# A change to a kernel

A Trainium2 kernel in Tile. Each change is traced through the code before it is run; then its result is given, and at the end why.

## The inputs

From the reference program:

~~~python
kernel_name = 'mk_sandwich_d2_jaxref_r8_d8c273'
~~~

The reference program's inputs, by name, type and shape:

~~~text
L0_attn_x: float32 [4, 1024, 128]
L0_attn_time_decay: float32 [128]
L0_attn_time_first: float32 [128]
L0_attn_time_shift: float32 [1, 1, 128]
L0_attn_Wk: float32 [128, 128]
L0_attn_Wv: float32 [128, 128]
L0_attn_Wr: float32 [128, 128]
L0_attn_Wck: float32 [512, 128]
L0_attn_Wcv: float32 [128, 512]
L0_attn_Wcr: float32 [128, 128]
L0_attn_ln1_w: float32 [128]
L0_attn_ln1_b: float32 [128]
L0_attn_ln2_w: float32 [128]
L0_attn_ln2_b: float32 [128]
L0_ffn_w_gate: float32 [16, 128]
L0_ffn_w1_e: float32 [16, 64, 128]
L0_ffn_w3_e: float32 [16, 64, 128]
L0_ffn_w2_e: float32 [16, 128, 64]
L0_ffn_w1_s: float32 [128, 128]
L0_ffn_w3_s: float32 [128, 128]
L0_ffn_w2_s: float32 [128, 128]
L1_attn_Wq: float32 [128, 128]
L1_attn_Wk: float32 [128, 128]
L1_attn_Wv: float32 [128, 128]
L1_attn_Wbeta: float32 [128, 32]
L1_attn_bbeta: float32 [32]
L1_attn_Wo: float32 [128, 128]
L1_attn_bo: float32 [128]
L1_attn_ln_gamma: float32 [128]
L1_attn_ln_beta: float32 [128]
L1_ffn_attn_norm_w: float32 [128]
L1_ffn_ffn_norm_w: float32 [128]
L1_ffn_wq: float32 [128, 128]
L1_ffn_wk: float32 [32, 128]
L1_ffn_wv: float32 [32, 128]
L1_ffn_wo: float32 [128, 128]
L1_ffn_gate_w: float32 [8, 128]
L1_ffn_expert_w: float32 [8, 128, 128]
~~~

## The kernel

This version passes the check below.

~~~python
from collections import deque
from contextlib import ExitStack
import numpy as np
import concourse.bass as bass
import concourse.tile as tile
from concourse import mybir
from concourse.masks import make_causal_mask, make_identity
from concourse._compat import with_exitstack
FP = mybir.dt.float32
BF = mybir.dt.bfloat16
AF = mybir.ActivationFunctionType
ALU = mybir.AluOpType
AX = mybir.AxisListType
PSUM = bass.MemoryType.PSUM
P = 128
NB = 4
T = 1024
CH = 512
NH = T // CH
NBLK = T // P
MASKED = -1.0e30
VECS = [
    "time_first", "time_shift", "ln1_w", "ln1_b", "ln2_w", "ln2_b", "bo", "ln_gamma",
    "ln_beta", "attn_norm_w", "ffn_norm_w", "bbeta0", "bbeta1",
]
VI = {n: i for i, n in enumerate(VECS)}
def r3(ap, a):
    return ap.rearrange("p (a b) -> p a b", a=a)
@with_exitstack
def sandwich(ctx: ExitStack, tc: tile.TileContext, x, vecs, cmats, rope, wa, wb, wc, wd, out):
    nc = tc.nc
    const = ctx.enter_context(tc.tile_pool(name="const", bufs=1))
    dram = ctx.enter_context(tc.tile_pool(name="dram", bufs=2, space=bass.MemoryType.DRAM))
    for_a, for_b = ExitStack(), ExitStack()
    pa = for_a.enter_context(tc.tile_pool(name="pa", bufs=1, side="left"))
    pb = for_b.enter_context(tc.tile_pool(name="pb", bufs=1, side="right"))
    nc.scalar.preload_act_table_set("natural_log_exp_and_others")
    cm = const.tile([P, 3 * P + 64], FP, name="cm")
    nc.sync.dma_start(out=cm, in_=cmats)
    center, mean, selden = (cm[:, i * P : (i + 1) * P] for i in range(3))
    into = r3(cm[:, 3 * P :], 2)
    vt = const.tile([P, len(VECS)], FP, name="vt")
    nc.sync.dma_start(out=vt, in_=vecs)
    def vec(name):
        i = VI[name]
        return vt[:, i : i + 1]
    xT = [const.tile([P, T], FP, name=f"xT{b}") for b in range(NB)]
    means = const.tile([P, NB, NBLK], FP, name="means")
    xtok = {}
    def load_x(b, h):
        xt = pa.tile([P, 4, P], FP, tag="xtok", name="xtok", bufs=2)
        nc.sync.dma_start(out=xt, in_=x[b, h * CH : (h + 1) * CH, :].rearrange("(n p) c -> p n c", p=P))
        xtok[b, h] = xt
    load_x(0, 0)
    wat = pa.tile([P, 12, P], FP, name="wat", bufs=1)
    nc.sync.dma_start(out=wat, in_=wa.rearrange("p (a b) -> p a b", a=12))
    load_x(0, 1)
    wbt = pb.tile([P, 3 * 1024 + 3 * 128 + 16], FP, name="wbt")
    nc.sync.dma_start(out=wbt, in_=wb)
    wct = const.tile([P, 4 * P + 32], FP, name="wct", bufs=1)
    nc.sync.dma_start(out=wct, in_=wc)
    ident = const.tile([P, P], FP, name="ident")
    make_identity(nc, ident)
    def filled(val, name):
        t = const.tile([P, 1], FP, name=name)
        nc.gpsimd.memset(t, val)
        return t
    one = filled(1.0, "one")
    eps5 = filled(1e-5, "eps5")
    eps6 = filled(1e-6, "eps6")
    eps10 = filled(1e-10, "eps10")
    eps11 = filled(1e-11, "eps11")
    class Room:
        def __init__(self, pool, stage, bufs, sbuf=None, own=""):
            self.pool, self.stage, self.bufs, self.sbuf, self.own = pool, stage, bufs, sbuf, own
        def __call__(self, shape, name, dt=FP):
            return self.pool.tile(shape, dt, tag="mm" + self.stage, name=name, bufs=self.bufs)
        def scratch(self, tag, shape=(P, CH), bufs=2):
            return self.sbuf.tile(list(shape), FP, tag=tag + self.own, name=tag, bufs=bufs)
    def chunk(h):
        return slice(h * CH, (h + 1) * CH)
    def rstd(var, eps, scale=1.0, to=None):
        r = var if to is None else to
        nc.scalar.activation(r, var, AF.Ln, bias=eps, scale=scale)
        nc.scalar.activation(r, r, AF.Exp, scale=-0.5)
        return r
    def mean_square(pp, src, bias=0.0):
        sq = pp.scratch("rs")
        nc.scalar.activation(sq, src, AF.Square, bias=bias)
        return project(pp, mean, sq, "ln_v")
    def sigmoid(dst, src, plus=0.0):
        nc.vector.tensor_scalar(dst, src, plus, -41.0, ALU.add, ALU.max)
        nc.scalar.activation(dst, dst, AF.Exp, scale=-1.0)
        nc.scalar.activation(dst, dst, AF.Ln, bias=one)
        nc.scalar.activation(dst, dst, AF.Exp, scale=-1.0)
    def project(pp, lhsT, rhs, name):
        ps = pp([P, CH], name)
        nc.tensor.matmul(ps, lhsT=lhsT, rhs=rhs, start=True, stop=True)
        return ps
    def topk(vals, nb, n_e, k, restart, pool):
        v8 = pool.tile([P, nb, 8], FP, name="v8")
        for n in range(nb):
            nc.vector.max(out=v8[:, n, :], in_=vals[:, n, :])
        shape = [P, nb, n_e]
        thr = v8[:, :, k - 1 : k].to_broadcast(shape)
        sel = pool.tile(shape, FP, name="sel")
        nc.vector.tensor_tensor(sel, vals, thr, op=ALU.is_gt)
        eq = pool.tile(shape, FP, name="eq")
        nc.vector.tensor_tensor(eq, vals, thr, op=ALU.is_equal)
        left = pool.tile([P, nb, 1], FP, name="left")
        nc.vector.tensor_reduce(left, sel, AX.X, ALU.add)
        nc.vector.tensor_scalar(left, left, -1.0, float(k), ALU.mult, ALU.add)
        nth = pool.tile(shape, FP, name="nth")
        flat = "p n e -> p (n e)"
        nc.vector.tensor_tensor_scan(
            nth.rearrange(flat), restart.rearrange(flat), eq.rearrange(flat), 0.0,
            op0=ALU.mult, op1=ALU.add,
        )
        nc.vector.tensor_tensor(nth, nth, left.to_broadcast(shape), op=ALU.is_le)
        nc.vector.tensor_mul(eq, eq, nth)
        nc.vector.tensor_add(sel, sel, eq)
        return sel
    def restarts(nb, n_e, pool, name):
        t = pool.tile([P, nb, n_e], FP, name=name, bufs=1)
        nc.gpsimd.memset(t, 1.0)
        nc.gpsimd.memset(t[:, :, 0:1], 0.0)
        return t
    def normalized(w, nb, n_e, plus, pool):
        s = pool.tile([P, nb, 1], FP, name="wsum")
        nc.vector.tensor_reduce(s, w, AX.X, ALU.add)
        if plus:
            nc.vector.tensor_scalar_add(s, s, plus)
        nc.vector.reciprocal(s, s)
        nc.vector.tensor_mul(w, w, s.to_broadcast([P, nb, n_e]))
    nfirst = const.tile([P, 1], FP, name="nfirst")
    nc.gpsimd.tensor_scalar_mul(nfirst, vec("time_first"), -1.0)
    def stage_a(b, pp):
        own = pp.own
        ts = vec("time_shift")
        def buf(tag, shape=(P, CH), bufs=1):
            return pa.tile(list(shape), FP, tag=tag + own, name=tag, bufs=bufs)
        x1 = buf("x1", (P, T))
        h2 = buf("h2", (P, T + 1))
        carry = buf("carry", (P, 4), 2)
        nc.gpsimd.tensor_copy(carry[:, 0:1], ts)
        nc.gpsimd.memset(carry[:, 1:2], 0.0)
        nc.gpsimd.memset(carry[:, 2:3], 1.0)
        nc.gpsimd.memset(carry[:, 3:4], 0.0)
        def chained(tag, which):
            t = buf(tag, (P, CH + 1))
            nc.gpsimd.tensor_copy(t[:, 0:1], carry[:, which : which + 1])
            return t
        def keep(t, which, h):
            if h + 1 < NH:
                nc.gpsimd.tensor_copy(carry[:, which : which + 1], t[:, CH : CH + 1])
        def sigmoid_steps(dst, src, plus=0.0):
            nc.vector.tensor_scalar(dst, src, plus, -41.0, ALU.add, ALU.max)
            yield
            nc.scalar.activation(dst, dst, AF.Exp, scale=-1.0)
            nc.scalar.activation(dst, dst, AF.Ln, bias=one)
            nc.scalar.activation(dst, dst, AF.Exp, scale=-1.0)
            yield
        for h in range(NH):
            c = chunk(h)
            if (b, h) not in xtok:
                load_x(b, h)
            xt = xtok[b, h]
            at = means[:, b, h * 4 : h * 4 + 4]
            nc.vector.tensor_reduce(at, xt, AX.X, ALU.add)
            nc.vector.tensor_scalar_mul(at, at, 1.0 / P)
            nc.gpsimd.tensor_sub(xt, xt, at.unsqueeze(2).to_broadcast([P, 4, P]))
            yield
            pt = pp([P, CH], "x_t")
            for j in range(4):
                nc.tensor.transpose(pt[:, j * P : (j + 1) * P], xt[:, j, :], ident)
            nc.scalar.copy(xT[b][:, c], pt)
            yield
            var = mean_square(pp, xT[b][:, c])
            yield
            rs = rstd(var, eps5, to=pp.scratch("rs"))
            both = rstd(var, eps10, scale=1.0 + 1e-5)
            yield
            nc.gpsimd.tensor_mul(x1[:, c], xT[b][:, c], rs)
            hs = chained("hs", 0)
            nc.vector.scalar_tensor_tensor(
                hs[:, 1:], xT[b][:, c], vec("ln1_w"), both, op0=ALU.mult, op1=ALU.mult
            )
            nc.vector.tensor_scalar_add(hs[:, 1:], hs[:, 1:], vec("ln1_b"))
            keep(hs, 0, h)
            yield
            xxx = buf("xxx")
            nc.gpsimd.tensor_sub(xxx, hs[:, 1:], hs[:, :CH])
            nc.vector.scalar_tensor_tensor(xxx, xxx, ts, hs[:, 1:], op0=ALU.mult, op1=ALU.add)
            yield
            k, v, r = buf("k"), buf("v"), buf("r")
            nc.scalar.copy(k, project(pp, wat[:, 0, :], xxx, "k_ps"))
            nc.vector.tensor_copy(v, project(pp, wat[:, 1, :], xxx, "v_ps"))
            yield
            later_r = sigmoid_steps(r, project(pp, wat[:, 2, :], xxx, "r_ps"))
            mx = chained("mx", 1)
            nc.vector.tensor_tensor_scan(mx[:, 1:], k, k, mx[:, 0:1], op0=ALU.max, op1=ALU.max)
            keep(mx, 1, h)
            yield
            next(later_r)
            d = buf("d")
            nc.gpsimd.tensor_sub(d, mx[:, :CH], mx[:, 1:])
            nc.scalar.activation(d, d, AF.Exp)
            ss = chained("ss", 2)
            nc.gpsimd.tensor_sub(ss[:, 1:], k, mx[:, 1:])
            nc.scalar.activation(ss[:, 1:], ss[:, 1:], AF.Exp)
            yield
            nc.vector.tensor_tensor_scan(ss[:, 1:], d, ss[:, 1:], ss[:, 0:1], op0=ALU.mult, op1=ALU.add)
            keep(ss, 2, h)
            yield from later_r
            nc.scalar.activation(d, ss[:, :CH], AF.Ln)
            yield
            nc.vector.tensor_add(d, d, mx[:, :CH])
            nc.vector.tensor_sub(d, d, k)
            yield
            e1, e2 = mx[:, :CH], k
            nc.vector.tensor_scalar_min(e1, d, 0.0)
            nc.scalar.activation(e1, e1, AF.Exp)
            nc.vector.tensor_scalar_max(e2, d, 0.0)
            nc.scalar.activation(e2, e2, AF.Exp, scale=-1.0)
            yield
            nc.vector.tensor_mul(e2, e2, v)
            aa = chained("aa", 3)
            nc.vector.tensor_tensor_scan(aa[:, 1:], e1, e2, aa[:, 0:1], op0=ALU.mult, op1=ALU.add)
            keep(aa, 3, h)
            yield
            yield from sigmoid_steps(d, d, nfirst)
            o = xxx
            nc.gpsimd.tensor_sub(o, aa[:, :CH], v)
            nc.vector.tensor_mul(o, o, d)
            yield
            nc.gpsimd.tensor_add(o, o, v)
            nc.vector.tensor_mul(o, o, r)
            yield
            nc.gpsimd.tensor_add(x1[:, c], x1[:, c], o)
            yield
            pc_ = project(pp, center, x1[:, c], "ln_c")
            var = mean_square(pp, pc_)
            yield
            rs = rstd(var, eps5, to=pp.scratch("rs"))
            yield
            now = h2[:, 1 + h * CH : 1 + (h + 1) * CH]
            nc.vector.scalar_tensor_tensor(now, pc_, vec("ln2_w"), rs, op0=ALU.mult, op1=ALU.mult)
            nc.vector.tensor_scalar_add(now, now, vec("ln2_b"))
            yield
        nc.gpsimd.tensor_copy(h2[:, 0:1], h2[:, T : T + 1])
        for h in range(NH):
            c = chunk(h)
            now = h2[:, 1 + h * CH : 1 + (h + 1) * CH]
            xx2 = buf("xxx")
            nc.gpsimd.tensor_sub(xx2, h2[:, c], now)
            nc.vector.scalar_tensor_tensor(xx2, xx2, ts, now, op0=ALU.mult, op1=ALU.add)
            yield
            rc = buf("r")
            later_r = sigmoid_steps(rc, project(pp, wat[:, 11, :], xx2, "rc_ps"))
            next(later_r)
            kcs = []
            for j in range(4):
                kc = pa.tile([P, CH], FP, tag="kc", name="kc", bufs=4)
                nc.scalar.activation(kc, project(pp, wat[:, 3 + j, :], xx2, "kc_ps"), AF.Relu)
                nc.scalar.activation(kc, kc, AF.Square)
                kcs.append(kc)
            pv = pp([P, CH], "vv_ps")
            for j in range(4):
                nc.tensor.matmul(pv, lhsT=wat[:, 7 + j, :], rhs=kcs[j], start=(j == 0), stop=(j == 3))
            yield
            yield from later_r
            nc.vector.tensor_mul(rc, pv, rc)
            nc.gpsimd.tensor_add(rc, rc, x1[:, c])
            yield
            pc_ = project(pp, center, rc, "ln_c")
            var = mean_square(pp, pc_)
            yield
            rs = rstd(var, eps5, to=pp.scratch("rs"))
            yield
            nc.vector.tensor_mul(rc, pc_, rs)
            nc.gpsimd.tensor_add(xT[b][:, c], xT[b][:, c], rc)
            yield
    tri = pb.tile([P, 4, 4], FP, name="tri")
    nc.gpsimd.memset(tri, 0.0)
    for g in range(1, 4):
        nc.gpsimd.memset(tri[:, g, :g], 1.0)
    restart16 = restarts(NBLK, 16, pb, "restart16")
    w1 = r3(wbt[:, 0:1024], 8)
    w3 = r3(wbt[:, 1024:2048], 8)
    w2 = r3(wbt[:, 2048:3072], 8)
    w1s, w3s, w2s = (wbt[:, 3072 + i * P : 3072 + (i + 1) * P] for i in range(3))
    wgate = wbt[:, 3456:3472]
    def centered(w3d, n, pool, name):
        m = pool.tile([P, n, 1], FP, name=name, bufs=1)
        nc.vector.tensor_reduce(m, w3d, AX.X, ALU.add)
        nc.vector.tensor_scalar_mul(m, m, 1.0 / P)
        nc.gpsimd.tensor_sub(w3d, w3d, m.to_broadcast([P, n, P]))
    centered(w2, 8, pb, "w2mean")
    centered(w2s.unsqueeze(1), 1, pb, "w2smean")
    ready_b = {}
    def gates_b(b, pp):
        n1 = []
        ready_b[b] = n1, dram.tile([16, 8, T], FP, tag="rows", name="rows")
        for h in range(NH):
            var = mean_square(pp, xT[b][:, chunk(h)])
            yield
            rs = rstd(var, eps5)
            n1.append(pb.tile([P, CH], FP, tag="n1", name="n1", bufs=3))
            nc.vector.tensor_mul(n1[h], xT[b][:, chunk(h)], rs)
            yield
        pg = pp([P, NBLK, 16], "gate_ps")
        for n in range(NBLK):
            nc.tensor.matmul(
                pg[:, n, :], lhsT=n1[n // 4][:, n % 4 * P : (n % 4 + 1) * P], rhs=wgate, start=True, stop=True
            )
        yield
        s = pb.tile([P, NBLK, 16], FP, name="s")
        nc.vector.tensor_scalar_max(s, pg, -87.0)
        nc.scalar.activation(s, s, AF.Exp, scale=-1.0)
        nc.vector.tensor_scalar_add(s, s, 1.0)
        nc.vector.reciprocal(s, s)
        pairs = s.rearrange("p n (a b) -> p (n a) b", b=2)
        hi = pb.tile([P, NBLK * 4, 2], FP, name="hi")
        lo = pb.tile([P, NBLK * 4, 2], FP, name="lo")
        flat = "p a b -> p (a b)"
        nc.vector.tensor_max(hi.rearrange(flat), pairs[:, :, 0], pairs[:, :, 1])
        nc.vector.tensor_tensor(lo.rearrange(flat), pairs[:, :, 0], pairs[:, :, 1], op=ALU.min)
        best = pb.tile([P, NBLK * 4], FP, name="best")
        nc.vector.tensor_max(best, hi[:, :, 0], hi[:, :, 1])
        second = pb.tile([P, NBLK * 4], FP, name="second")
        nc.vector.tensor_tensor(second, hi[:, :, 0], hi[:, :, 1], op=ALU.min)
        other = pb.tile([P, NBLK * 4], FP, name="other")
        nc.vector.tensor_max(other, lo[:, :, 0], lo[:, :, 1])
        nc.vector.tensor_max(second, second, other)
        nc.vector.tensor_add(best, best, second)
        shape = [P, NBLK, 4, 4]
        mine = r3(best, NBLK).unsqueeze(3).to_broadcast(shape)
        theirs = r3(best, NBLK).unsqueeze(2).to_broadcast(shape)
        gt = pb.tile(shape, FP, name="gt")
        nc.vector.tensor_tensor(gt, theirs, mine, op=ALU.is_gt)
        ge = pb.tile(shape, FP, name="ge")
        nc.vector.tensor_tensor(ge, theirs, mine, op=ALU.is_equal)
        nc.vector.tensor_mul(ge, ge, tri.unsqueeze(1).to_broadcast(shape))
        nc.vector.tensor_add(gt, gt, ge)
        allowed = pb.tile([P, NBLK, 4], FP, name="allowed")
        nc.vector.tensor_reduce(allowed, gt, AX.X, ALU.add)
        nc.vector.tensor_single_scalar(allowed, allowed, 2.0, op=ALU.is_lt)
        masked = pb.tile([P, NBLK, 16], FP, name="masked")
        m4 = masked.rearrange("p n (g e) -> p n g e", g=4)
        a4 = allowed.unsqueeze(3).to_broadcast(shape)
        nc.vector.tensor_mul(m4, s.rearrange("p n (g e) -> p n g e", g=4), a4)
        sel = topk(masked, NBLK, 16, 4, restart16, pb)
        nc.vector.tensor_mul(sel, sel, s)
        normalized(sel, NBLK, 16, 1e-6, pb)
        yield
        for h in range(NH):
            pt = pp([16, CH], "comb_ps")
            for j in range(4):
                nc.tensor.transpose(pt[:, j * P : (j + 1) * P], sel[:, h * 4 + j, :], ident)
            comb = pb.tile([16, CH], FP, tag="comb", name="comb")
            nc.scalar.copy(comb, pt)
            nc.sync.dma_start(
                out=ready_b[b][1][:, :, chunk(h)], in_=comb.unsqueeze(1).to_broadcast([16, 8, CH])
            )
            yield
    def stage_b(b, pp):
        n1, rows = ready_b.pop(b)
        pairs_of = rows.rearrange("(c e) k t -> c (e k) t", e=2)
        for h in range(NH):
            c = chunk(h)
            py = pp([P, CH], "y_ps")
            hid = []
            def add_up(last):
                w, a = hid.pop(0)
                nc.tensor.matmul(py, lhsT=w, rhs=a, start=(w is w2s), stop=last)
            for j in [8, 0, 1, 2, 3, 4, 5, 6, 7]:
                shared = j == 8
                pgate = project(pp, w1s if shared else w1[:, j, :], n1[h], "g_ps")
                pup = project(pp, w3s if shared else w3[:, j, :], n1[h], "u_ps")
                a = pb.tile([P, CH], FP, tag="hid", name="hid", bufs=4)
                nc.vector.tensor_scalar_max(a, pgate, -41.0)
                g = pb.tile([P, CH], FP, tag="g", name="g", bufs=2)
                nc.scalar.activation(g, a, AF.Exp, scale=-1.0)
                nc.scalar.activation(g, g, AF.Ln, bias=one)
                nc.scalar.activation(g, g, AF.Exp, scale=-1.0)
                nc.vector.tensor_mul(a, pup, a)
                if not shared:
                    gate = pb.tile([P, CH], FP, tag="gate", name="gate", bufs=3)
                    nc.sync.dma_start(out=gate, in_=pairs_of[j][:, c].unsqueeze(1).to_broadcast([16, 8, CH]))
                    nc.gpsimd.tensor_mul(a, a, gate)
                nc.vector.tensor_mul(a, a, g)
                hid.append((w2s if shared else w2[:, j, :], a))
                if len(hid) > 2:
                    add_up(False)
                yield
            add_up(False)
            add_up(True)
            rs = rstd(mean_square(pp, py), eps5, to=pp.scratch("rs"))
            nc.vector.tensor_mul(rs, py, rs)
            nc.gpsimd.tensor_add(xT[b][:, c], xT[b][:, c], rs)
            yield
    wqk = [wct[:, i * P : (i + 1) * P] for i in range(2)]
    wv_c, wo_c = wct[:, 2 * P : 3 * P], wct[:, 3 * P : 4 * P]
    wbeta = wct[:, 4 * P :].rearrange("p (h c) -> p h c", c=2)
    wrot = const.tile([P, 2, P], FP, name="wrot", bufs=1)
    for i in range(2):
        src = wqk[i].rearrange("p (h a d) -> p h a d", a=2, d=4)
        dst = wrot[:, i, :].rearrange("p (h a d) -> p h a d", a=2, d=4)
        nc.gpsimd.tensor_copy(dst[:, :, 0, :], src[:, :, 1, :])
        nc.gpsimd.tensor_copy(dst[:, :, 1, :], src[:, :, 0, :])
    wbrep = const.tile([P, 2, P], FP, name="wbrep", bufs=1)
    for c in range(2):
        nc.gpsimd.tensor_copy(
            wbrep[:, c, :].rearrange("p (h d) -> p h d", d=8),
            wbeta[:, :, c : c + 1].to_broadcast([P, 16, 8]),
        )
    centered(wo_c.unsqueeze(1), 1, const, "womean")
    gcenter = const.tile([P, P], FP, name="gcenter", bufs=1)
    nc.vector.tensor_scalar_mul(gcenter, center, vec("ln_gamma"))
    less = const.tile([P, 2], FP, name="less", bufs=1)
    with tc.tile_pool(name="pp0", bufs=1, space=PSUM) as pp0:
        for i, name in enumerate(("bo", "ln_beta")):
            ps = pp0.tile([P, 1], FP, name="less_ps", bufs=1)
            nc.tensor.matmul(ps, lhsT=center, rhs=vec(name), start=True, stop=True)
            nc.vector.tensor_copy(less[:, i : i + 1], ps)
    bo_c, beta_c = less[:, 0:1], less[:, 1:2]
    rope3 = rope.rearrange("p (a t) -> p a t", a=2)
    LAG = 8
    def wait_for_it():
        for _ in range(LAG):
            yield
    def mean_square_steps(pp, src):
        sq = pp.scratch("rs")
        nc.scalar.activation(sq, src, AF.Square)
        yield
        ps = project(pp, mean, sq, "ln_v")
        yield
        return ps
    def stage_c(b, pp, banks=None):
        own = {"n": 0}
        def state(i):
            if banks is None:
                return pc.tile([P, CH], FP, tag=f"st{i}", name=f"st{i}")
            tags = ["qs", "st0", "qs", "st1", "qs", "beta0", "qs", "st0", "qs", "st1", "beta1", "phi0"]
            tag = tags[own["n"] % len(tags)]
            own["n"] += 1
            return pc.tile([P, CH], FP, tag=tag, name=f"st{i}", bufs={"qs": 5, "st0": 2, "st1": 2}.get(tag, 1))
        behind_c = pc.tile([P, 2, 9], FP, tag="behind_c", name="behind_c")
        for h in range(NH):
            c = chunk(h)
            n2 = pc.tile([P, CH], FP, tag="n2", name="n2", bufs=1)
            if banks is None:
                phi = [pc.tile([P, CH], FP, tag=f"phi{i}", name=f"phi{i}", bufs=1) for i in range(2)]
                beta = [pc.tile([P, CH], FP, tag=f"beta{i}", name=f"beta{i}", bufs=1) for i in range(2)]
            else:
                phi = [
                    banks.tile([P, CH], FP, tag="q", name="q_phi"),
                    pc.tile([P, CH], FP, tag="phi1", name="phi1", bufs=1),
                ]
                beta = [banks.tile([P, CH], FP, tag=f"beta{i}", name=f"beta{i}_ps") for i in range(2)]
            turn = pc.tile([P, 2, CH], FP, tag="turn", name="turn", bufs=1)
            nc.sync.dma_start(out=turn, in_=rope3[:, :, c])
            var = yield from mean_square_steps(pp, xT[b][:, c])
            rs = rstd(var, eps5)
            yield
            nc.vector.tensor_mul(n2, xT[b][:, c], rs)
            yield
            pv = project(pp, wv_c, n2, "v_ps")
            yield
            v = pc.tile([P, CH], FP, tag="o", name="v")
            nc.scalar.copy(v, pv)
            yield
            rows = dram.tile([P, CH], FP, tag="v", name="v_rows")
            nc.sync.dma_start(out=rows, in_=v)
            by_e = rows.rearrange("(h e) t -> e h t", e=8)
            for i in range(2):
                straight = project(pp, wqk[i], n2, "qk_ps")
                yield
                u = pc.tile([P, CH], FP, tag="u", name="u", bufs=1)
                w = pc.tile([P, CH], FP, tag="w", name="w", bufs=1)
                nc.vector.tensor_mul(u, straight, turn[:, 0, :])
                turned = project(pp, wrot[:, i, :], n2, "rot_ps")
                yield
                nc.vector.tensor_mul(w, turned, turn[:, 1, :])
                if banks is None:
                    pbt = project(pp, wbrep[:, i, :], n2, "beta_ps")
                else:
                    pbt = beta[i]
                    nc.tensor.matmul(pbt, lhsT=wbrep[:, i, :], rhs=n2, start=True, stop=True)
                yield
                nc.gpsimd.tensor_add(u, u, w)
                nc.vector.tensor_scalar(beta[i], pbt, vec(f"bbeta{i}"), -41.0, ALU.add, ALU.max)
                yield
                nc.vector.tensor_scalar_min(w, u, 0.0)
                nc.scalar.activation(beta[i], beta[i], AF.Exp, scale=-1.0)
                nc.scalar.activation(beta[i], beta[i], AF.Ln, bias=one)
                yield
                nc.scalar.activation(w, w, AF.Exp)
                nc.scalar.activation(beta[i], beta[i], AF.Exp, scale=-1.0)
                yield
                nc.vector.scalar_tensor_tensor(phi[i], u, 0.0, w, op0=ALU.max, op1=ALU.add)
                nc.vector.tensor_scalar(beta[i], beta[i], 0.001, 0.999, ALU.max, ALU.min)
                yield
            q, k = phi
            order = [8, 0, 1, 2, 3, 4, 5, 6, 7]
            values, kvs, sts, sums_e = {}, {8: k}, {}, {}
            def fetch(e):
                values[e] = pc.tile([P, CH], FP, tag="vrep", name="vrep", bufs=3)
                nc.sync.dma_start(out=values[e], in_=by_e[e].unsqueeze(1).to_broadcast([16, 8, CH]))
            def keyed(e):
                kvs[e] = pc.tile([P, CH], FP, tag="kv", name="kv")
                nc.gpsimd.tensor_mul(kvs[e], values.pop(e), k)
            def scan(e, i):
                if i == 0:
                    sts[e] = [state(m) for m in range(2)]
                before = behind_c[:, i, e : e + 1]
                nc.vector.tensor_tensor_scan(
                    sts[e][i], beta[i], kvs[e], before if h else 0.0, op0=ALU.mult, op1=ALU.add,
                )
            def add(e):
                s0, s1 = sts.pop(e)
                if h + 1 < NH:
                    for i, st in enumerate((s0, s1)):
                        nc.scalar.copy(behind_c[:, i, e : e + 1], st[:, CH - 1 : CH])
                if banks is None:
                    sums_e[e] = [pc.tile([P, CH], FP, tag="qs", name="qs", bufs=5)]
                    nc.gpsimd.tensor_add(sums_e[e][0], s0, s1)
                else:
                    sums_e[e] = [s0, s1]
            def times_q(e):
                for s_ in sums_e[e]:
                    nc.vector.tensor_mul(s_, s_, q)
            for e in range(3):
                fetch(e)
            os = []
            for n, e in enumerate(order + [None, None, None]):
                if n + 1 < len(order):
                    keyed(order[n + 1])
                if e is not None:
                    scan(e, 0)
                    yield
                    scan(e, 1)
                    if 0 <= e < 5:
                        fetch(e + 3)
                yield
                if 1 <= n <= len(order):
                    add(order[n - 1])
                yield
                if 2 <= n <= len(order) + 1:
                    times_q(order[n - 2])
                yield
                if n == 3:
                    den = pp([P, CH], "den_ps")
                    parts = sums_e.pop(8)
                    for m, s_ in enumerate(parts):
                        nc.tensor.matmul(den, lhsT=selden, rhs=s_, start=(m == 0), stop=(m == len(parts) - 1))
                    yield
                    qz = pc.tile([P, CH], FP, tag="qz", name="qz", bufs=1)
                    nc.scalar.activation(qz, den, AF.Ln, bias=eps6)
                    nc.scalar.activation(qz, qz, AF.Exp, scale=-1.0)
                if n in ((7, 11) if banks is None else (6, 10)):
                    part = n // 8
                    pn = pp([P, CH], "num_ps")
                    four = [sums_e.pop(4 * part + e4) for e4 in range(4)]
                    for m in range(len(four[0])):
                        for e4 in range(4):
                            nc.tensor.matmul(
                                pn[32 * e4 : 32 * e4 + 32, :], lhsT=into[:, part, :], rhs=four[e4][m],
                                start=(m == 0), stop=(m == len(four[0]) - 1),
                            )
                    yield
                    o = pc.tile([P, CH], FP, tag="o", name="o")
                    nc.vector.tensor_mul(o, pn, qz)
                    os.append(o)
            yield
            po = pp([P, CH], "o_ps")
            for i in range(2):
                nc.tensor.matmul(po, lhsT=wo_c, rhs=os[i], start=(i == 0), stop=(i == 1))
            yield
            hh = pc.tile([P, CH], FP, tag="u", name="hh", bufs=1)
            nc.vector.scalar_tensor_tensor(hh, po, bo_c, n2, op0=ALU.add, op1=ALU.add)
            yield
            var = yield from mean_square_steps(pp, hh)
            rs = rstd(var, eps5)
            yield
            nc.vector.tensor_mul(hh, hh, rs)
            yield
            pg = project(pp, gcenter, hh, "g_ps")
            yield
            ho = pc.tile([P, CH], FP, tag="w", name="ho", bufs=1)
            nc.scalar.activation(ho, pg, AF.Identity, bias=beta_c)
            yield
            var = yield from mean_square_steps(pp, ho)
            rs = rstd(var, eps5)
            yield
            nc.vector.tensor_mul(ho, ho, rs)
            yield
            yield
            nc.gpsimd.tensor_add(xT[b][:, c], xT[b][:, c], ho)
            yield
    def whole(steps):
        for _ in steps:
            pass
    pp_c = ctx.enter_context(tc.tile_pool(name="pp1c", bufs=1, space=PSUM))
    banks_b, banks_a, banks_q = ExitStack(), ExitStack(), ExitStack()
    pp_b = banks_b.enter_context(tc.tile_pool(name="pp1b", bufs=1, space=PSUM))
    pp_a = banks_a.enter_context(tc.tile_pool(name="pp1a", bufs=1, space=PSUM))
    SIDE, BEHIND = 3, 12
    rooms_a = [Room(pp_a, "a", 3, pa, f"_{i}") for i in range(SIDE)]
    room_b = Room(pp_b, "b", 3, pb)
    running, waiting = [], list(range(NB))
    count = 0
    while running or waiting:
        if waiting and (len(running) == 0 or (len(running) < SIDE and count >= BEHIND)):
            b = waiting.pop(0)
            running.append(stage_a(b, rooms_a[b % SIDE]))
            count = 0
        running = [g for g in running if not next(g, True)]
        count += 1
    banks_a.close()
    for_a.close()
    pc = ctx.enter_context(tc.tile_pool(name="pc", bufs=2, side="left", reuse_waits="tile"))
    room_c = Room(pp_c, "c", 2, pc)
    def experts_b(b):
        ahead = gates_b(b + 1, room_b) if b + 1 < NB else iter(())
        for n, _ in enumerate(stage_b(b, room_b)):
            if n in (3, 5) or 10 < n < 18:
                next(ahead, None)
        whole(ahead)
    pp_q = banks_q.enter_context(tc.tile_pool(name="pp1q", bufs=1, space=PSUM, reuse_waits="tile"))
    whole(gates_b(0, room_b))
    experts_b(0)
    whole(stage_c(0, room_c, pp_q))
    pk = ctx.enter_context(tc.tile_pool(name="pk", bufs=1, side="left", reuse_waits="tile"))
    pe = ctx.enter_context(tc.tile_pool(name="pe", bufs=2, side="left", reuse_waits="tile"))
    room_f = room_c
    wdt = pk.tile([P, 128 + 32 + 32 + 128 + 8], FP, name="wdt")
    nc.sync.dma_start(out=wdt, in_=wd[:, 0:328])
    identb = pk.tile([P, P], BF, name="identb")
    nc.gpsimd.tensor_copy(identb, ident)
    later = pk.tile([P, 4, P], BF, name="later")
    m = pe.tile([P, P], FP, tag="a", name="m", bufs=1)
    make_causal_mask(nc, m, MASKED)
    for k in range(4):
        nc.gpsimd.tensor_copy(later[:, k, :], m)
    wv_d, wo_d, wgate_d = wdt[:, 160:192], wdt[:, 192:320], wdt[:, 320:328]
    restart8 = restarts(4, 8, pk, "restart8")
    QSCALE = float(1.0 / np.sqrt(8).astype(np.float32))
    KROWS, ROWS = 72, 75
    keys_r = [pk.tile([P, NH, 4, CH], BF, name=f"keys_r{i}") for i in range(2)]
    for kr in keys_r:
        nc.gpsimd.memset(kr[64:128], -1.0)
    def parts3(dst, src):
        nc.gpsimd.tensor_sub(src, src, dst[:, 0])
        nc.gpsimd.tensor_copy(dst[:, 1], src)
        nc.gpsimd.tensor_sub(dst[:, 2], src, dst[:, 1])
    n3s, qrs, vas, drams, sums, pavs = {}, {}, {}, {}, {}, {}
    held = deque()
    behind_it = deque()
    moving = deque()
    now, due = [0], []
    def later_on(ticks, fn):
        due.append((now[0] + ticks, fn))
    def heads(b, h):
        c = chunk(h)
        if h == 0:
            vas[b] = pe.tile([P, NBLK, 4, 32], FP, tag="va", name="va")
            nc.gpsimd.memset(vas[b], 0.0)
            nc.gpsimd.memset(vas[b][:, :, :, 8:9], 1.0)
            drams[b] = (
                dram.tile([NH, 3, P, CH], BF, tag="dq", name="dq"),
                dram.tile([NH, 3, 32, CH], BF, tag="dk", name="dk"),
            )
        dq, dk = drams[b]
        n3 = n3s[b, h] = pe.tile([P, CH], FP, tag="n3", name="n3", bufs=4)
        a = pe.tile([P, CH], FP, tag="a", name="a", bufs=1)
        var = yield from mean_square_steps(room_f, xT[b][:, c])
        rs = rstd(var, eps5, to=room_f.scratch("rs"))
        both = rstd(var, eps11, scale=1.0 + 1e-6)
        yield
        nc.gpsimd.tensor_mul(n3, xT[b][:, c], rs)
        nc.vector.scalar_tensor_tensor(a, xT[b][:, c], vec("attn_norm_w"), both, op0=ALU.mult, op1=ALU.mult)
        yield
        for w, n, scale, to, name in (
            (wdt[:, 128:160], 32, 1.0, dk, "k"), (wdt[:, 0:128], P, QSCALE, dq, "q"),
        ):
            ps = room_f([n, CH], name + "_ps")
            nc.tensor.matmul(ps, lhsT=w, rhs=a, start=True, stop=True)
            yield
            whole_ = pe.tile([n, CH], FP, tag="whole", name=name + "w", bufs=1)
            part = pe.tile([n, 3, CH], BF, tag="part", name=name + "p", bufs=2)
            nc.scalar.activation(part[:, 0], ps, AF.Copy, scale=scale)
            nc.scalar.activation(whole_, ps, AF.Copy, scale=scale)
            yield
            parts3(part, whole_)
            yield
            yield
            nc.sync.dma_start(out=to[h].rearrange("i p t -> p i t"), in_=part)
            yield
        pv = room_f([P, 4, 32], "v_ps")
        for j in range(4):
            nc.tensor.matmul(pv[:, j, :], lhsT=a[:, j * P : (j + 1) * P], rhs=wv_d, start=True, stop=True)
        yield
        for j in range(4):
            nc.vector.tensor_copy(vas[b][:, h * 4 + j, :, 0:8], r3(pv[:, j, :], 4))
        yield
    def spread(b, h):
        dq, dk = drams[b]
        kr = keys_r[b % 2]
        qr = qrs[b, h] = pe.tile([P, 16, CH], BF, tag="qr", name="qr")
        for i in range(3):
            for j in range(3):
                rows = slice(3 * i + j, KROWS, 9)
                nc.sync.dma_start(
                    out=kr[rows, h].rearrange("r g t -> r (g t)"),
                    in_=dk[h, j].rearrange("(d g) t -> d (g t)", d=8),
                )
                nc.sync.dma_start(
                    out=qr[rows].rearrange("r h t -> r (h t)"),
                    in_=dq[h, i].rearrange("(d h) t -> d (h t)", d=8),
                )
                yield
    def maxima(b, i):
        qr, kr = qrs[b, i // 4], keys_r[b % 2]
        tb = slice(i % 4 * P, (i % 4 + 1) * P)
        half = i // 4
        n_s = (i % 4 + 1) * P
        in_bank = CH // n_s
        ms = pe.tile([P, 2, 16], FP, tag="ms", name="ms", bufs=3)
        def late(h0):
            sc = to_max([P, CH], "sm")
            view = r3(sc[:, : in_bank * n_s], in_bank)
            for k in range(in_bank):
                h = h0 + k
                nc.tensor.matmul(
                    view[:, k, :], lhsT=qr[0:KROWS, h, tb], rhs=kr[0:KROWS, half, h // 4, 0:n_s],
                    start=(k == 0), stop=False, skip_group_check=True,
                )
            nc.tensor.matmul(
                view[:, :, n_s - P :], lhsT=identb, rhs=later[:, :in_bank, :], start=False, stop=True,
                skip_group_check=True,
            )
            nc.vector.tensor_reduce(ms[:, 0, h0 : h0 + in_bank], view, AX.X, ALU.max)
        def early(h):
            sc = to_max([P, CH], "sm")
            nc.tensor.matmul(sc, lhsT=qr[0:KROWS, h, tb], rhs=kr[0:KROWS, 0, h // 4, :], start=True, stop=True)
            nc.vector.tensor_reduce(ms[:, 1, h : h + 1], sc, AX.X, ALU.max)
        def rows():
            mp = pe.tile([P, 3, 16], BF, tag="mp", name="mp", bufs=3)
            left = pe.tile([P, 16], FP, tag="ml", name="ml", bufs=3)
            top = ms[:, 0]
            if half:
                nc.vector.tensor_max(top, top, ms[:, 1])
            nc.vector.tensor_copy(mp[:, 0], top)
            nc.vector.tensor_sub(left, top, mp[:, 0])
            nc.vector.tensor_copy(mp[:, 1], left)
            nc.vector.tensor_sub(mp[:, 2], left, mp[:, 1])
            def turned():
                pm = to_max([48, P], "m_ps", BF)
                nc.tensor.transpose(pm, mp.rearrange("p i h -> p (i h)"), identb)
                def kept():
                    mt = pe.tile([48, P], BF, tag="mt", name="mt", bufs=3)
                    nc.vector.tensor_copy(mt, pm)
                    def placed():
                        for k in range(3):
                            nc.sync.dma_start(
                                out=qr[KROWS + k : KROWS + k + 1, :, tb], in_=mt[16 * k : 16 * k + 16, :]
                            )
                    later_on(3, placed)
                later_on(1, kept)
            later_on(5, turned)
        units = [lambda h0=h0: late(h0) for h0 in range(0, 16, in_bank)]
        if half:
            units += [lambda h=h: early(h) for h in range(16)]
        return units + [rows]
    def weighted(b, i):
        qr, kr, va = qrs[b, i // 4], keys_r[b % 2], vas[b]
        tb = slice(i % 4 * P, (i % 4 + 1) * P)
        def products():
            for _ in range(4):
                j, g, pr = held.popleft()[1:]
                if (j, g) == (0, 0):
                    pavs[b, i] = pp([P, CH], "av")
                nc.tensor.matmul(
                    pavs[b, i][32 * g : 32 * g + 32, :], lhsT=va[:, j, g, :], rhs=pr, start=(j == 0), stop=(j == i),
                )
            if j == i:
                later_on(1, finish)
        def unit(j, g):
            sc = scores([P, CH], "sc")
            nc.tensor.matmul(
                sc, lhsT=kr[0:ROWS, j // 4, g, j % 4 * P : (j % 4 + 1) * P], rhs=qr[0:ROWS, 4 * g : 4 * g + 4, tb],
                start=True, stop=True,
            )
            pr = pd.tile([P, CH], FP, tag="pr", name="pr", bufs=10)
            nc.scalar.activation(pr, sc, AF.Exp)
            if j == i:
                every = r3(pr, 4)
                nc.gpsimd.affine_select(
                    out=every, in_=every, compare_op=ALU.is_ge, fill=0.0, base=0,
                    pattern=[[0, 4], [1, P]], channel_multiplier=-1,
                )
            held.append((products, j, g, pr))
            if len(held) > 7:
                held[0][0]()
        def finish():
            av = pd.tile([P, CH], FP, tag="avs", name="av_sb")
            nc.scalar.copy(av, pavs.pop((b, i)))
            if i % 4 == 0:
                sums[b, i // 4] = dram.tile([4, 4, 9, CH], FP, tag="sums", name="sums")
            to = sums[b, i // 4].rearrange("g r d t -> g d r t")
            def stored():
                for g in range(4):
                    nc.sync.dma_start(out=to[g][:, :, tb], in_=r3(av[32 * g : 32 * g + 9, :], 4))
                if i % 4 == 3:
                    behind_it.append(experts(b, i // 4))
            later_on(4, stored)
        return [lambda j=j, g=g: unit(j, g) for j in range(i + 1) for g in range(4)]
    def project_out(b, h):
        n3, of = n3s[b, h], sums.pop((b, h))
        num = pd.tile([P, CH], FP, tag="share", name="num", bufs=3)
        den = pd.tile([P, CH], FP, tag="every", name="den", bufs=4)
        heads_of = of.rearrange("g r d t -> (g r) d t")
        nc.sync.dma_start(out=den, in_=heads_of[:, 8:9].to_broadcast([16, 8, CH]))
        nc.sync.dma_start(out=num, in_=heads_of[:, 0:8])
        yield from wait_for_it()
        nc.scalar.activation(den, den, AF.Ln)
        nc.scalar.activation(den, den, AF.Exp, scale=-1.0)
        yield
        yield
        nc.gpsimd.tensor_mul(num, num, den)
        yield
        yield
        yield
        po = room_f([P, CH], "wo_ps")
        nc.tensor.matmul(po, lhsT=wo_d, rhs=num, start=True, stop=True)
        nc.vector.tensor_add(n3, po, n3)
        yield
    def experts(b, h):
        yield from wait_for_it()
        yield from project_out(b, h)
        c = chunk(h)
        hT = n3s[b, h]
        n4 = pd.tile([P, CH], FP, tag="n4", name="n4", bufs=1)
        var = yield from mean_square_steps(room_f, hT)
        rs = rstd(var, eps6)
        yield
        nc.vector.scalar_tensor_tensor(n4, hT, vec("ffn_norm_w"), rs, op0=ALU.mult, op1=ALU.mult)
        yield
        pg = room_f([P, 4, 8], "gate_ps")
        for n in range(4):
            nc.tensor.matmul(pg[:, n, :], lhsT=n4[:, n * P : (n + 1) * P], rhs=wgate_d, start=True, stop=True)
        yield
        lg = pd.tile([P, 4, 8], FP, name="lg")
        nc.vector.tensor_copy(lg, pg)
        yield
        sel = topk(lg, 4, 8, 2, restart8, pd)
        top = pd.tile([P, 4, 1], FP, name="top")
        nc.vector.tensor_reduce(top, lg, AX.X, ALU.max)
        nc.vector.tensor_sub(lg, lg, top.to_broadcast([P, 4, 8]))
        yield
        nc.scalar.activation(lg, lg, AF.Exp)
        yield
        yield
        nc.vector.tensor_mul(sel, sel, lg)
        normalized(sel, 4, 8, 0.0, pd)
        yield
        yield
        yield
        pt = room_f([8, CH], "comb_ps")
        for n in range(4):
            nc.tensor.transpose(pt[:, n * P : (n + 1) * P], sel[:, n, :], ident)
        yield
        comb = pd.tile([8, CH], FP, tag="last", name="comb", bufs=1)
        nc.scalar.copy(comb, pt)
        yield
        yield
        row = dram.tile([8, CH], FP, tag="row", name="row")
        nc.sync.dma_start(out=row, in_=comb)
        yield
        gates = []
        def spread_gate():
            every = pd.tile([P, CH], FP, tag="every", name="every", bufs=4)
            nc.sync.dma_start(out=every, in_=row[len(gates)].partition_broadcast(P))
            gates.append(every)
        for e in range(4):
            spread_gate()
        yield from wait_for_it()
        y = room_f([P, CH], "y")
        nc.tensor.matmul(y, lhsT=center, rhs=hT, start=True, stop=False)
        shares = []
        def weigh():
            shares.append(pd.tile([P, CH], FP, tag="share", name="share", bufs=3))
            nc.gpsimd.tensor_mul(shares[-1], n4, gates[len(shares) - 1])
        weigh()
        yield
        weigh()
        yield
        for e in range(8):
            if 1 <= e < 5:
                spread_gate()
            if e < 6:
                weigh()
            yield
            nc.tensor.matmul(y, lhsT=wexp[:, e, :], rhs=shares[e], start=False, stop=(e == 7))
            yield
        nc.scalar.copy(n4, y)
        yield
        var = yield from mean_square_steps(room_f, n4)
        rs = rstd(var, eps5)
        yield
        nc.vector.tensor_mul(n4, n4, rs)
        yield
        nc.gpsimd.tensor_add(n4, n4, xT[b][:, c])
        yield
        yield
        px = room_f([P, 4, P], "x_t")
        for j in range(4):
            nc.tensor.transpose(px[:, j, :], n4[:, j * P : (j + 1) * P], ident)
        yield
        last = pd.tile([P, 4, P], FP, tag="last", name="last", bufs=1)
        nc.vector.tensor_add(last, px, means[:, b, h * 4 : h * 4 + 4].unsqueeze(2).to_broadcast([P, 4, P]))
        for _ in range(4):
            yield
        nc.sync.dma_start(
            out=out[b, h * CH : (h + 1) * CH, :].rearrange("(n p) c -> p n c", p=P), in_=last,
        )
        yield
    AHEAD = 2
    blocks = [(b, i) for b in range(NB) for i in range(NBLK)]
    def units_of(n):
        first = weighted(*blocks[n])
        second = []
        if n + AHEAD < len(blocks):
            b, i = blocks[n + AHEAD]
            assert (b, i // 4) in qrs
            while moving:
                whole(moving.popleft())
            second = maxima(b, i)
        done = 0
        for k, u in enumerate(first):
            yield u
            while done < len(second) and (done + 1) * len(first) <= (k + 1) * len(second):
                yield second[done]
                done += 1
        yield from second[done:]
    ready = set()
    def front():
        for b in range(1, NB):
            if b >= 2:
                yield from stage_c(b, room_f)
            for h in range(NH):
                yield from heads(b, h)
                ready.add((b, h))
    coming = front()
    PER_TICK, PER_TICK_BEHIND = 0.5, 0.85
    owed = [0.0, 0.0]
    def advance():
        if next(coming, True):
            owed[0] = -1.0e9
    def tick():
        now[0] += 1
        while due and min(due, key=lambda d: d[0])[0] <= now[0]:
            first = min(due, key=lambda d: d[0])
            due.remove(first)
            first[1]()
        if moving and next(moving[0], True):
            moving.popleft()
        owed[0] += PER_TICK
        if owed[0] >= 1.0:
            owed[0] -= 1.0
            advance()
        owed[1] = min(owed[1] + PER_TICK_BEHIND, 1.0)
        if behind_it and owed[1] >= 1.0:
            owed[1] -= 1.0
            if next(behind_it[0], True):
                behind_it.popleft()
    for h in range(NH):
        whole(heads(0, h))
        whole(spread(0, h))
    for b in range(1, NB):
        experts_b(b)
    whole(stage_c(1, room_c, pp_q))
    banks_q.close()
    banks_b.close()
    for_b.close()
    pd = ctx.enter_context(tc.tile_pool(name="pd", bufs=2, side="right", reuse_waits="tile"))
    pm, ps, pav = (
        ctx.enter_context(tc.tile_pool(name="pp2" + n, bufs=1, space=PSUM, reuse_waits="tile")) for n in "msd"
    )
    to_max, scores, pp = Room(pm, "m", 3), Room(ps, "s", 2), Room(pav, "d", 1)
    wexp = pd.tile([P, 8, P], FP, name="wexp", bufs=1)
    nc.sync.dma_start(out=wexp, in_=wd[:, 328:].rearrange("p (e o) -> p e o", e=8))
    centered(wexp, 8, pd, "wmean")
    with tc.manual_schedule():
        for n in range(AHEAD):
            for u in maxima(*blocks[n]):
                u()
                tick()
        for n, (b, i) in enumerate(blocks):
            if i == 0 and b:
                while (b, 1) not in ready:
                    advance()
                later_on(8, lambda b=b: moving.append(spread(b, 1)))
            if i == 5 and b + 1 < NB:
                while (b + 1, 0) not in ready:
                    advance()
                moving.append(spread(b + 1, 0))
            for u in units_of(n):
                u()
                tick()
        while held:
            held[0][0]()
            tick()
        while due or behind_it:
            tick()
def _constants():
    cmats = np.zeros((P, 3 * P + 64), np.float32)
    cmats[:, :P] = np.eye(P, dtype=np.float32) - np.float32(1 / P)
    cmats[:, P : 2 * P] = np.float32(1 / P)
    head = np.arange(P) // 8
    row = np.arange(P)
    cmats[:, 2 * P : 3 * P] = head[:, None] == (row % 16)[None, :]
    for i in range(2):
        cmats[:, 3 * P + 48 * i : 3 * P + 48 * i + 16] = head[:, None] == np.arange(16)[None, :]
    inv = np.float32(1.0) / np.power(np.float32(10000.0), np.arange(0, 8, 2, dtype=np.float32) / np.float32(8))
    freq = np.arange(T, dtype=np.float32)[:, None] * inv.astype(np.float32)[None, :]
    cos, sin = np.cos(freq).T, np.sin(freq).T
    rope = np.zeros((P, 2, T), np.float32)
    for p in range(P):
        rope[p, 0] = cos[p % 4]
        rope[p, 1] = sin[p % 4] if p % 8 >= 4 else -sin[p % 4]
    return cmats, rope.reshape(P, -1)
def _arrays(i):
    cmats, rope = _constants()
    a = {n: np.asarray(v) for n, v in i.items()}
    L0, F0, L1, F1 = "L0_attn_", "L0_ffn_", "L1_attn_", "L1_ffn_"
    bbeta = a[L1 + "bbeta"].reshape(16, 2)
    by_name = {
        "time_first": a[L0 + "time_first"], "time_shift": a[L0 + "time_shift"].reshape(P),
        "ln1_w": a[L0 + "ln1_w"], "ln1_b": a[L0 + "ln1_b"], "ln2_w": a[L0 + "ln2_w"], "ln2_b": a[L0 + "ln2_b"],
        "bo": a[L1 + "bo"], "ln_gamma": a[L1 + "ln_gamma"], "ln_beta": a[L1 + "ln_beta"],
        "attn_norm_w": a[F1 + "attn_norm_w"], "ffn_norm_w": a[F1 + "ffn_norm_w"],
        "bbeta0": np.repeat(bbeta[:, 0], 8), "bbeta1": np.repeat(bbeta[:, 1], 8),
    }
    def rows(w):
        return w.reshape(-1, P, w.shape[1]).transpose(1, 0, 2).reshape(P, -1)
    wa = [a[L0 + "Wk"].T, a[L0 + "Wv"].T, a[L0 + "Wr"].T, a[L0 + "Wck"].T, rows(a[L0 + "Wcv"].T), a[L0 + "Wcr"].T]
    wb = [
        a[F0 + "w1_e"].reshape(1024, P).T, a[F0 + "w3_e"].reshape(1024, P).T,
        rows(a[F0 + "w2_e"].transpose(0, 2, 1).reshape(1024, P)),
        a[F0 + "w1_s"].T, a[F0 + "w3_s"].T, a[F0 + "w2_s"].T, a[F0 + "w_gate"].T,
    ]
    wo_rows = a[L1 + "Wo"].reshape(16, 2, 4, P).transpose(2, 1, 0, 3).reshape(P, P)
    wc = [a[L1 + "Wq"], a[L1 + "Wk"], a[L1 + "Wv"], wo_rows, a[L1 + "Wbeta"]]
    def by_d(w):
        return w.reshape(P, -1, 8).transpose(0, 2, 1).reshape(P, -1)
    wd = [
        by_d(a[F1 + "wq"].T), by_d(a[F1 + "wk"].T), a[F1 + "wv"].T, a[F1 + "wo"].T, a[F1 + "gate_w"].T,
        a[F1 + "expert_w"].reshape(1024, P).T,
    ]
    return {
        "x": a[L0 + "x"], "vecs": np.stack([by_name[n] for n in VECS], axis=1), "cmats": cmats, "rope": rope,
        **{n: np.concatenate(w, axis=1) for n, w in (("wa", wa), ("wb", wb), ("wc", wc), ("wd", wd))},
    }
def kernel(**inputs):
    import concourse.bacc as _bacc
    from concourse.bass_utils import run_bass_kernel_spmd as _run
    nc = _bacc.Bacc("TRN2", target_bir_lowering=False, num_devices=1)
    arrays, args = {}, []
    for name, a in _arrays(inputs).items():
        a = np.ascontiguousarray(a)
        arrays[f"in_{name}_dram"] = a
        args.append(nc.dram_tensor(f"in_{name}_dram", a.shape, mybir.dt.from_np(a.dtype), kind="ExternalInput").ap())
    out = nc.dram_tensor("out_0_dram", (NB, T, P), FP, kind="ExternalOutput").ap()
    with tile.TileContext(nc) as tc:
        sandwich(tc, *args, out)
    r = _run(nc, [arrays], core_ids=[0])
    return r.results[0]["out_0_dram"]
~~~

## The check

Each version is built for the chip and then run in the instruction-level simulator with its race detector on. The run must end, and the outputs must be finite and agree with the reference within bounds. A version can fail by a data race, a semaphore race, a deadlock, NaN or inf, wrong values, a read of memory that it has not written, or a refusal by the build. The simulator fills memory that was never written with NaN and refuses most reads of bytes that still belong to an earlier tile. Tile gives a tile its slot at its first write; tiles of one tag take their slots in the order in which the code first writes them, while other ready work may be reordered; a deadlock over slots is found when the kernel is built. The race detector takes semaphore waits and drains, with what follows from them, as order. Queue order serves between TensorE's matmuls and transposes, except in the row-tile case below; on another engine it does not order a compute instruction's write after an earlier compute instruction's read, whatever the distance. It also counts as data races, when nothing orders them, two engines on one PSUM bank and 32-partition quadrant, reads included; two matmuls from different row tiles of one tiling mode into one bank and quadrant; and two Pool instructions in which different Q7 cores both read or both write the same 16 partitions, the cores being counted from each operand's start partition. A wait on an engine's compute instruction covers its earlier compute instructions. Most reads of SBUF or PSUM bytes last written under another tensor's name are refused, padding included.

## Change 1, to the kernel above

~~~diff
--- before.py
+++ after.py
@@ -433,6 +433,7 @@
         sq = pp.scratch("rs")
         nc.scalar.activation(sq, src, AF.Square)
         yield
+        yield
         ps = project(pp, mean, sq, "ln_v")
         yield
         return ps
@@ -584,6 +585,7 @@
             rs = rstd(var, eps5)
             yield
             nc.vector.tensor_mul(hh, hh, rs)
+            yield
             yield
             pg = project(pp, gcenter, hh, "g_ps")
             yield
@@ -681,6 +683,7 @@
         nc.gpsimd.tensor_mul(n3, xT[b][:, c], rs)
         nc.vector.scalar_tensor_tensor(a, xT[b][:, c], vec("attn_norm_w"), both, op0=ALU.mult, op1=ALU.mult)
         yield
+        yield
         for w, n, scale, to, name in (
             (wdt[:, 128:160], 32, 1.0, dk, "k"), (wdt[:, 0:128], P, QSCALE, dq, "q"),
         ):
@@ -766,9 +769,10 @@
                             nc.sync.dma_start(
                                 out=qr[KROWS + k : KROWS + k + 1, :, tb], in_=mt[16 * k : 16 * k + 16, :]
                             )
+                        placed_rows.add((b, i))
                     later_on(3, placed)
                 later_on(1, kept)
-            later_on(5, turned)
+            later_on(9, turned)
         units = [lambda h0=h0: late(h0) for h0 in range(0, 16, in_bank)]
         if half:
             units += [lambda h=h: early(h) for h in range(16)]
@@ -847,6 +851,7 @@
         yield
         nc.vector.scalar_tensor_tensor(n4, hT, vec("ffn_norm_w"), rs, op0=ALU.mult, op1=ALU.mult)
         yield
+        yield
         pg = room_f([P, 4, 8], "gate_ps")
         for n in range(4):
             nc.tensor.matmul(pg[:, n, :], lhsT=n4[:, n * P : (n + 1) * P], rhs=wgate_d, start=True, stop=True)
@@ -945,6 +950,7 @@
                 done += 1
         yield from second[done:]
     ready = set()
+    placed_rows = set()
     def front():
         for b in range(1, NB):
             if b >= 2:
@@ -953,7 +959,7 @@
                 yield from heads(b, h)
                 ready.add((b, h))
     coming = front()
-    PER_TICK, PER_TICK_BEHIND = 0.5, 0.85
+    PER_TICK, PER_TICK_BEHIND = 0.5, 0.65
     owed = [0.0, 0.0]
     def advance():
         if next(coming, True):
@@ -970,7 +976,7 @@
         if owed[0] >= 1.0:
             owed[0] -= 1.0
             advance()
-        owed[1] = min(owed[1] + PER_TICK_BEHIND, 1.0)
+        owed[1] = min(owed[1] + PER_TICK_BEHIND, 1.5)
         if behind_it and owed[1] >= 1.0:
             owed[1] -= 1.0
             if next(behind_it[0], True):
@@ -1006,6 +1012,8 @@
                 while (b + 1, 0) not in ready:
                     advance()
                 moving.append(spread(b + 1, 0))
+            while (b, i) not in placed_rows:
+                tick()
             for u in units_of(n):
                 u()
                 tick()
~~~

### Trace

1. The hunks, in order.
 - `mean_square_steps`: one more `yield` between the Square into `sq` (tag `rs`, 2 slots) and `project` (tag `mmc`, 2 banks).
 - `stage_c`: one more `yield` after `tensor_mul(hh, hh, rs)`.
 - `heads`: one more `yield` after `a` and `n3` are written.
 - `maxima`: `turned` is due 9 ticks after `rows` instead of 5, and `placed` adds `(b, i)` to a set. Tags `mp`, `mt`, `mmm` and `qr` rows 72 to 74 are involved.
 - `experts`: one more `yield` before `pg`.
 - `placed_rows = set()` is new.
 - `PER_TICK_BEHIND` goes from 0.85 to 0.65, and its cap from 1.0 to 1.5.
 - The block loop ticks until `(b, i)` is in `placed_rows`.

2. Scope of the new name. `placed_rows.add((b, i))` has the indentation of `for k in range(3)`, so it belongs to `placed`. There `b, i` are the arguments of `maxima`. The set is bound in `sandwich` before the first `maxima` call. The name resolves.

3. Does the new loop end, and is it needed? `maxima(0,0)` has 4 late units plus `rows`, so `rows` runs at now=4. `turned` is due at 13, `kept` at 14, `placed` at 17. `maxima(0,1)` has 8+1 units, so the prologue ends at tick 14 with the rows not placed. Without the guard, `weighted(0,0)` would read `qr[0:ROWS]` with rows 72..74 unwritten. The guard ticks to 17, `placed` fires, and the loop leaves. Block (0,1): `rows` ran at now=13, so it is placed at 26, while block 0 lasts 21 ticks from 17. It is ready by 38.

4. Middle and last blocks. Units per block n are `weighted` 4(i+1) plus `maxima` of n+2 (5, 9, 17, 17, 21, 25, 33, 33): 21, 25, 33, 41, 53, 57, 33, 41, total 304 per batch but the last. `rows` for n+2 comes last in block n, and 13 ticks pass within block n+1, whose shortest length is 21. Block 31 gets its rows from block 29, and block 30 has 28 ticks. Every `rows` runs, so no wait is endless.

5. Slots around the longer delay. `mp` has 3 slots and is freed by the transpose 9 ticks later; successive `rows` in the prologue are 9 ticks apart (now=4 and 13), then farther, so two at most are live. In `turned`, `pm` takes one of three `mmm` banks until `kept` a tick later; each `sc` is reduced inside its own unit. `mt` lives 3 ticks. Could `qr` be reused before a late `placed`? The third `qr` is first written by `spread(b+1,0)` at block 5, after weighted blocks 0..3 have been emitted, which the guard puts after their `placed`. These fit.

6. Does the lower rate starve `experts`? The old cap gives 0.85, then 1.0, then 0: one step in two ticks. The new sequence is 0.65, 1.3→0.3, 0.95, 1.5→0.5, 1.15→0.15, 0.8, 1.45→0.45: about 0.65 steps per tick. The nominal drop is an actual rise from 0.5. `experts` yields: 8 + 14 in `project_out`, then 3, 1, 2, 1, 1, 1, 2, 3, 1, 2, 1, 8, 2, 16, 1, 3, 1, 1, 2, 1, 4, 1 = 80, so 81 calls, about 125 ticks. Two halves arrive per 304 ticks, so the backlog stays bounded.

7. `n3` has 4 slots: does any fifth write come before its predecessor's last read in program order? The last read is `matmul(y, lhsT=center, rhs=hT)` at step 48. Block 3 ends at tick 137 and `experts(0,0)` is queued near 152, so it reaches step 48 near 226. The front takes 18 steps per `heads` and 87 per half of `stage_c`: `heads(2,0)` begins at step 36+174=210, tick 420. `heads(2,1)` comes near tick 456 and needs `experts(0,1)`, queued near 340, at step 48 near 414. This is the narrowest, about 40 ticks, and it closes. `heads(3,0)` is forced at block (2,5), tick 798, and needs `experts(1,0)` at about 539. `heads(3,1)`, near 834, needs `experts(1,1)` at about 718.

8. `sums` is in the `dram` pool, `bufs=2`. The third is written by `stored` for (1,0), early in block (1,1), while `project_out(0,0)` reads at its queue step 8, near tick 165. The fourth is near 500 against 352; the fifth near 655 against 478; the sixth near 805 against 657. `va[2]` is first written at `heads(2,0)`, near 420; the products of (0,7) are out near 330. `va[3]` at 798 against 634. The `dq`/`dk` of batch 0 are spread before the manual part; those of batch 1 last by `spread(1,1)` near tick 340. All precede.

9. Front readiness with longer generators. `(1,0)` is wanted at tick 190 and finishes near 36. `(2,0)` is wanted at 494 and is ready near 456. `(3,0)` is late, and `while (b + 1, 0) not in ready: advance()` forces it. Forced steps run with `experts` suspended anywhere; does that exhaust the two `mmc` banks? `experts` holds at most one (`y` from center to `nc.scalar.copy(n4, y)`, with no other `room_f` in between), and the front holds one at a time: `straight` is read before `turned` is made, `den` before `pn`. Two banks suffice.

10. Tag `rs`, 2 slots, with `sq` now held over two yields. In `heads`, `sq` is read by the matmul before `scratch("rs")` is taken again, so the front holds one and `experts` the other. `a`, `hh`, `n4` (one slot each) belong to one generator at a time. No cycle appears.

11. `moving`: `spread(b,1)` starts 8 ticks into block (b,0); `maxima(b,4)` is asked for at block 2, 46 ticks in, so `assert (b, i // 4) in qrs` holds. The one block that ticks in the guard is n=0, where `b` is 0 and nothing is queued.

12. Values and races. No operand, shape, flag or index changes; each moved reader still follows its writer in program order, and Tile supplies the semaphores. How `reuse_waits` and `manual_schedule` work inside is not printed. Outside the manual part, `whole` swallows the new yields.

13. Weighing. The riskiest access is `weighted(0,0)` reading `qr` rows 72..74 before the later `placed`; `while (b, i) not in placed_rows: tick()` closes it. The second is `n3` reuse at `heads(2,1)`, with about 40 ticks of room. The forecast is a pass.

Verdict before the run: it passes the check (chance of passing: 93 in 100).

### Result

The version passed the check. It also gave the right result on a Trainium2 chip.

## Why change 1 passed

A near version deadlocked:

~~~text
DeadlockException: Deadlock detected!
Tile n3_6491 (needed by I-6557, InstTensorTensor from kernel.py::683) is waiting for a slot of tag 'n3' (without tag= or offset=, a tile's tag is its name) of pool 'pe' (bufs=4); all of that tag's slots are held by n3_2265, n3_3876, n3_4063, n3_6268.
Tile qw_6645 (needed by I-6648, InstActivation from kernel.py::696) is waiting for a slot of tag 'whole' of pool 'pe' (bufs=1); all of that tag's slots are held by kw_6586.
Tile sc_6684 (needed by I-6685, InstMatmult from kernel.py::795) is waiting for a slot of tag 'mms' of pool 'pp2s' (bufs=2); all of that tag's slots are held by sc_6649, sc_6674.
[cut]
~~~

From that version to this one:

~~~diff
--- before.py
+++ after.py
@@ -960,5 +960,5 @@
                 ready.add((b, h))
     coming = front()
-    PER_TICK, PER_TICK_BEHIND = 0.6, 0.65
+    PER_TICK, PER_TICK_BEHIND = 0.5, 0.65
     owed = [0.0, 0.0]
     def advance():
~~~

The deciding place is the `n3` tag, `bufs=4`. The fifth and sixth tiles come from `heads(2,0)` and `heads(2,1)`. The sixth needs the slot of `heads(0,1)`, whose last read is `nc.tensor.matmul(y, lhsT=center, rhs=hT, start=True, stop=False)` in `experts(0,1)`. That generator is queued near tick 342 and reaches the matmul on its 49th call. At about 0.65 calls a tick, this falls near 417.

The front writes the sixth `n3` on call 228 + 5 = 233. `PER_TICK` of 0.5 puts that near tick 466, after the release.

The near version differs only in `PER_TICK` 0.6, which puts the write near 389, before the release. Its message fits: `n3_6491`, needed by an InstTensorTensor (likely `nc.gpsimd.tensor_mul(n3, ...)`), waits while `n3_2265`, `n3_3876`, `n3_4063`, `n3_6268` hold all four slots. These are likely (0,1), (1,0), (1,1) and (2,0); the message does not name batches. The waits for `qw_6645` and `sc_6684` likely follow from it.

The deciding rule is in the task's statement and the message: a tag's tile waits at its first write for a slot, and the last reader of the old tile must not be placed behind that wait. The tick figures are counted by hand from the code, not run.

The trace in hindsight. Step 7 decided it: it named `heads(2,1)` against `experts(0,1)` as "the narrowest, about 40 ticks", and this is the tag the near version deadlocked on. Counting the write itself, call 233, gives about 50 ticks.

One figure in step 7 is false: it puts `heads(3,1)` near tick 834, but the forced loop at tick 798 runs `advance()` until `heads(3,0)` has finished, and that last call already takes the first step of `heads(3,1)`. Its `n3` write on its fifth call is thus about 8 ticks later, near 806. That is still well after `experts(1,1)` at about 718, so the conclusion stands. The rest of the recount agrees: 304 units per batch but the last, 18 steps per `heads`, 87 per `stage_c` half, 80 yields in `experts`, the first `placed` at tick 17.

Step 13 ranked the `qr` rows above `n3`; the near run shows `n3` is sensitive to the rate, while no run tests the guard's removal. Step 12 notes that `reuse_waits` and `manual_schedule` are not printed. The pass settles that doubt for this version's build.

To carry over. When a change alters the rates or yields of interleaved generators under a manual schedule, count for each shared tag the tick of the write that reuses a slot and the tick of the old tile's last read, and where the write is emitted first, check that the read is not placed behind its wait.
